# A change to a kernel

A Trainium2 kernel in raw Bass. Each change is traced through the code before it is run; then its result is given, and at the end why.

## The inputs

The reference program's inputs, by name, type and shape:

~~~text
L0_attn_x: float32 [4, 512, 256]
L0_attn_W_K: float32 [16, 128, 256]
L0_attn_W_Q: float32 [16, 128, 256]
L0_attn_W_V: float32 [16, 128, 256]
L0_attn_W_O: float32 [256, 2048]
L0_ffn_down_w: float32 [256, 128]
L0_ffn_down_b: float32 [128]
L0_ffn_up_w: float32 [128, 256]
L0_ffn_up_b: float32 [256]
L0_ffn_router_w: float32 [256, 8]
L0_ffn_router_b: float32 [8]
L0_ffn_shared_w1: float32 [128, 128]
L0_ffn_shared_b1: float32 [128]
L0_ffn_shared_w2: float32 [128, 128]
L0_ffn_shared_b2: float32 [128]
L0_ffn_core_w: float32 [256, 256]
L0_ffn_core_b: float32 [256]
L0_ffn_e0_w1: float32 [128, 128]
L0_ffn_e0_b1: float32 [128]
L0_ffn_e0_w2: float32 [128, 128]
L0_ffn_e0_b2: float32 [128]
L0_ffn_e1_w1: float32 [128, 256]
L0_ffn_e1_b1: float32 [256]
L0_ffn_e1_w2: float32 [256, 128]
L0_ffn_e1_b2: float32 [128]
L0_ffn_e2_w1: float32 [128, 384]
L0_ffn_e2_b1: float32 [384]
L0_ffn_e2_w2: float32 [384, 128]
L0_ffn_e2_b2: float32 [128]
L0_ffn_e3_w1: float32 [128, 512]
L0_ffn_e3_b1: float32 [512]
L0_ffn_e3_w2: float32 [512, 128]
L0_ffn_e3_b2: float32 [128]
L0_ffn_e4_w1: float32 [128, 128]
L0_ffn_e4_b1: float32 [128]
L0_ffn_e4_w2: float32 [128, 128]
L0_ffn_e4_b2: float32 [128]
L0_ffn_e5_w1: float32 [128, 256]
L0_ffn_e5_b1: float32 [256]
L0_ffn_e5_w2: float32 [256, 128]
L0_ffn_e5_b2: float32 [128]
L0_ffn_e6_w1: float32 [128, 384]
L0_ffn_e6_b1: float32 [384]
L0_ffn_e6_w2: float32 [384, 128]
L0_ffn_e6_b2: float32 [128]
L0_ffn_e7_w1: float32 [128, 512]
L0_ffn_e7_b1: float32 [512]
L0_ffn_e7_w2: float32 [512, 128]
L0_ffn_e7_b2: float32 [128]
L0_c: float32 [4, 256]
L0_wmod: float32 [256, 1536]
~~~

## The kernel

This version passes the check below. Parts that the changes do not touch are left out, as marked.

~~~python
from contextlib import ExitStack
import concourse.bass as bass
from concourse import mybir
F32 = mybir.dt.float32
F32R = mybir.dt.float32r
U32 = mybir.dt.uint32
ALU = mybir.AluOpType
ACT = mybir.ActivationFunctionType
AX = mybir.AxisListType
B, S, D, H, DH = 4, 512, 256, 16, 128
NU = B * H
NG = 4
HID = [128, 256, 384, 512, 128, 256, 384, 512]
NC = sum(HID) // 128
EXPERT = [e for e, h in enumerate(HID) for _ in range(h // 128)]
LAG = 3
EULER = 2.718281828459045
WARM = 56
INV = 1.0 / float(DH) ** 0.5
BIG = 3.0e38
F_W1, F_DOWN, F_CORE, F_SH1, F_SH2, F_UP, F_RT = 0, 2560, 2816, 3328, 3456, 3584, 3840
F_END = 3856
W2_END = NC * 128
C_ID, C_MASK, C_EXM, C_IOTA, C_COST, C_RB, C_ONE, C_END = 0, 128, 640, 800, 808, 816, 824, 832
B_DOWN, B_SH1, B_B1, B_SH2, B_END = 0, 1, 2, 22, 23
P_OFF = [0, 128, 384, 768]
S_AT = [(1, 0), (2, 256), (1, 128), (0, 0)]
S_ORDER = [(1, [0, 2]), (0, [3]), (2, [1])]
T_OFF = [0, 512, 1024, 896]
T_AT = [0, 0, 0, 384]
T_COLS = {0: (0, 512), 1: (512, 1024), 2: (1024, 1280)}
T_ORDER = [(2, [2]), (1, [1, 3]), (0, [0])]
def unit(u):
    return u // 16, (u % 16) // 4, u % 4
def attention_plan():
    pre, post = {}, {}
    def put(where, i, *events):
        where.setdefault(i, []).extend(events)
    put(post, 0, ("mg",), ("ms",), ("d0",))
    for b in (1, 2, 3):
        put(post, 3 * b - 3, ("lnp", b))
        put(pre, 3 * b - 2, ("lnn", b))
        put(post, 3 * b - 2, ("h", b, 0))
        put(post, 3 * b - 2 + (b > 1), ("h", b, 1))
    for n in range(4, 16):
        put(pre, 16 * (n // 4 - 1) + 5 + 2 * (n % 4), ("wh", n))
    for n in range(16, 20):
        put(pre, 34 + n, ("wh", n))
    for b in range(3):
        put(post, 53 + 4 * b, ("x2", b))
        put(pre, 54 + 4 * b, ("x2n", b))
        put(post, 54 + 4 * b, ("h2", b, 0))
        put(post, 55 + 4 * b, ("h2", b, 1))
    for b in range(2):
        put(post, 56 + 4 * b, ("r", b))
        put(post, 57 + 4 * b, ("ra", b))
        put(post, 58 + 4 * b, ("rb", b))
        put(post, 59 + 4 * b, ("wt", b))
    put(pre, 62, ("wh", 20), ("wh", 21))
    plan = [("mod0",), ("lnp", 0), ("wh", 0), ("mod",), ("lnn", 0), ("wh", 1), ("wh", 2), ("b1",),
            ("h", 0, 0), ("h", 0, 1), ("q", 0), ("k", 0), ("S", 0), ("q", 1), ("k", 1), ("norm", 0), ("wh", 3),
            ("v", 0, 0), ("v", 0, 1), ("T", 0)]
    for i in range(NU):
        if i + 1 < NU:
            plan.append(("S", i + 1))
        if i + 2 < NU:
            plan += [("q", i + 2), ("k", i + 2)]
        if i + 1 < NU:
            plan.append(("norm", i + 1))
        if i >= 2:
            plan.append(("wo", i // 2 - 1, i % 2))
        plan += pre.get(i, [])
        plan.append(("z", i))
        if i + 2 < NU:
            plan.append(("v", i // 2 + 1, i % 2))
        plan += post.get(i, [])
        if i + 1 < NU:
            plan.append(("T", i + 1))
        if i + 2 == NU:
            plan.append(("dn", 0))
    return plan
def ffn_plan():
    last = NU // 2 - 1
    at = {(0, 1): [("wh", 22), ("wo", last, 0), ("wo", last, 1), ("wl", 0), ("wl", 1), ("wl", 2), ("wl", 3)],
          (0, 3): [("x2", 3)], (0, 5): [("x2n", 3)], (0, 6): [("h2", 3, 0)], (0, 7): [("h2", 3, 1)],
          (0, 9): [("hs", 0, 0)], (0, 11): [("gx", 0, 0), ("hs", 0, 1)], (0, 12): [("r", 2)], (0, 13): [("gx", 0, 1)],
          (0, 15): [("dn", 1)], (0, 17): [("ra", 2)], (0, 18): [("dta", 0)], (0, 19): [("dta", 1)],
          (0, 20): [("dta", 2), ("dt",)], (1, 1): [("rb", 2)], (1, 12): [("wt", 2), ("r", 3)],
          (1, 17): [("ra", 3)], (1, 20): [("rb", 3)], (2, 12): [("wt", 3)]}
    for t in range(1, B):
        at[t, 7] = [("D", t - 1), ("o", t - 1)]
        at[t, 9] = [("up", t - 1, 0)]
        at[t, 11] = [("up", t - 1, 1)]
        for j, ev in ((13, ("hs", t, 0)), (15, ("gx", t, 0)), (15, ("hs", t, 1)), (17, ("gx", t, 1))):
            at.setdefault((t, j), []).append(ev)
        if t + 1 < B:
            at.setdefault((t, 19), []).append(("dn", t + 1))
    chunks = B * (NC + 1)
    plan = []
    for n in range(chunks + LAG):
        if n < chunks:
            plan.append(("w1", n))
        if n >= LAG:
            plan.append(("w2", n - LAG))
        plan += at.get(divmod(n, NC + 1), [])
        if n >= LAG and EXP_OF(n - LAG) != EXP_OF(n - LAG + 1):
            t, e = EXP_OF(n - LAG)
            plan.append(("acc", t, e))
            if e and 8 * t + e + 3 < 8 * B:
                plan.append(("wl", 8 * t + e + 3))
    plan += [("D", B - 1), ("o", B - 1), ("up", B - 1, 0), ("up", B - 1, 1)]
    return plan
def EXP_OF(n):
    t, j = divmod(n, NC + 1)
    return t, (0 if j == 0 else 1 + EXPERT[j - 1])
MISC = {"h": True, "q": True, "k": True, "v": True, "z": True, "wo": False, "h2": True, "r": False,
        "dn": True, "up": False, "wt": False, "D": False, "mg": False, "ms": False, "dt": False}
def build(nc, x, ct, wmod, wat, wfa, wfb, cst, bcol, b2, ub, cb, out, scr, scw):
    plan = attention_plan() + ffn_plan()
    use, rd = {}, {}
    for ev in plan:
        if ev[0] in MISC:
# ... lines 123 to 133 left out
    for ev in plan:
        if ev[0] in ("h", "h2"):
            wo_before[ev] = sum(1 for w in plan[:plan.index(ev)] if w[0] == "wo")
    with ExitStack() as ctx:
        def sb(name, cols, dt=F32, parts=128):
            return ctx.enter_context(nc.sbuf_tensor(name, [parts, cols], dt))
        def sem(name):
            return ctx.enter_context(nc.semaphore(name))
        hh, hl = sb("hh", 4096, F32R), sb("hl", 4096, F32R)
        W = [sb("W0", 8192, F32R), sb("W1", 8192, F32R)]
        X = sb("X", 4096)
        tmp = sb("tmp", 1024)
        fb = sb("fb", 1024)
        stage = sb("stage", 2048)
        cc = sb("cc", C_END)
        gab = sb("gab", 2048)
        bc = sb("bc", B_END)
        rows = sb("rows", 128 + 1024, parts=8)
        oub = sb("oub", 256)
        modt = sb("modt", 32)
        sil = sb("sil", 32)
        mv = sb("mv", 8 + 24)
        rs = sb("rs", 16)
        sm = sb("sm", 4)
# ... lines 158 to 160 left out
        rt = sb("rt", 256)
# ... lines 162 to 164 left out
        Dz = sb("Dz", 128, mybir.dt.bfloat16)
        Dm = sb("Dm", 128, parts=8)
        g0z = sb("g0z", 320, F32R)
        with ExitStack() as att:
            def sa(name, cols, dt=F32):
                return att.enter_context(nc.sbuf_tensor(name, [128, cols], dt))
# ... lines 171 to 174 left out
            PB = sa("PB", 1280)
        Gr = sb("Gr", 4096, F32R)
        ur = sb("ur", 2048, F32R)
        gxh, gxl = sb("gxh", 2048, F32R), sb("gxl", 2048, F32R)
        oh, ol = sb("oh", 512, F32R), sb("ol", 512, F32R)
        prod = sb("prod", 1024)
        G32 = sb("G32", 1024)
        u0 = sb("u0", 512)
        PS = [ctx.enter_context(nc.psum_tensor(f"S{n}", [128, 512], F32)) for n in range(3)]
        PT = [ctx.enter_context(nc.psum_tensor(f"T{n}", [128, 512], F32)) for n in range(2)] + [PS[2]]
        M = [ctx.enter_context(nc.psum_tensor(f"M{n}", [128, 512], F32)) for n in range(3)]
# ... lines 186 to 188 left out
        s_ct, s_wm, s_wm2, s_c, s_b, s_bc, s_g = (sem(n) for n in ("s_ct", "s_wm", "s_wm2", "s_c", "s_b", "s_bc", "s_g"))
# ... lines 190 to 192 left out
        mf, mh, me = sem("mf"), sem("mh"), sem("me")
        s_S, s_M, s_E, s_N, s_T = (sem(n) for n in ("s_S", "s_M", "s_E", "s_N", "s_T"))
        s_ph, s_pl = sem("s_ph"), sem("s_pl")
        s_v, s_a, s_mh = sem("s_v"), sem("s_a"), sem("s_mh")
        s_ve, s_r0, s_xn = sem("s_ve"), sem("s_r0"), sem("s_xn")
        s_lg, s_le, s_wg = sem("s_lg"), sem("s_le"), sem("s_wg")
        s_f1, s_gh, s_gl, s_o, s_ac = (sem(n) for n in ("s_f1", "s_gh", "s_gl", "s_o", "s_ac"))
        s_y, s_hs, s_xg, s_xl = (sem(n) for n in ("s_y", "s_hs", "s_xg", "s_xl"))
        s_g0, s_gz, s_dt, s_dc = (sem(n) for n in ("s_g0", "s_gz", "s_dt", "s_dc"))
        s_z = sem("s_z")
        s_pa, s_oc = sem("s_pa"), sem("s_oc")
        s_ws = [sem(f"s_ws{t}") for t in range(B)]
        s_wb = [sem(f"s_wb{n}") for n in range(4)]
        s_fin, s_out = sem("s_fin"), sem("s_out")
        def bank(ev):
            return M[use[ev] % 3]
        def hT(b, k):
            s = slice(b * 1024 + k * 512, b * 1024 + k * 512 + 512)
            return hh[:, s], hl[:, s]
        def hTc(b, k, c):
            s = slice(b * 1024 + k * 512 + c * 128, b * 1024 + k * 512 + c * 128 + 128)
            return hh[:, s], hl[:, s]
        def wt(slot, at, n):
            return W[slot][:, at:at + n], W[slot][:, 4096 + at:4096 + at + n]
        def zs(h):
            return zt[:, h * 1024:h * 1024 + 512], zt[:, h * 1024 + 512:h * 1024 + 1024]
        def u_at(t):
            o = (t % 2) * 1024
            return ur[:, o:o + 512], ur[:, o + 512:o + 1024]
        def gx_at(t, k):
            o = (t % 2) * 1024 + k * 512
            return gxh[:, o:o + 512], gxl[:, o:o + 512]
        def u32(t):
            return stage[:, 512:1024] if t else u0[:]
        def acc_at(t):
            return stage[:, 1024 + (t % 2) * 512:1536 + (t % 2) * 512]
        def Gs(n):
            o = (n % 4) * 1024
            return Gr[:, o:o + 512], Gr[:, o + 512:o + 1024]
        def wb_at(i):
            o = (i % 2) * 512
            return (gab if i % 4 < 2 else tmp)[:, o:o + 512]
        def wT(t):
            return rows[0:8, 128 + (t % 2) * 512:640 + (t % 2) * 512]
        def xn_at(ev):
            return stage[:, 0:1024] if ev[:2] in (("h2", 3), ("x2n", 3)) else tmp[:]
        def lane(pair, a, n):
            return pair[0][:, a:a + n], pair[1][:, a:a + n]
        def piece(n):
            if n < 16:
                return wat[n // 4][:, (n % 4) * 1024:(n % 4) * 1024 + 1024], (n // 4) % 2, (n % 4) * 1024, 1024
            if n < 20:
                a = (n - 16) * 1024
                w = min(1024, F_END - a)
                return wfa[:, a:a + w], 0, a, w
            a = (n - 20) * 1024
            w = min(1024, W2_END - a)
            return wfb[:, a:a + w], 1, a, w
        def piece_after(n):
            if n < 8:
                return None
            if n < 20:
                return ("wo", 8 * (n // 4) - 9, 1)
            return ("v", NU // 2 - 1, 1)
        block = ctx.enter_context(nc.Block())
        @block.sync
        def _(sp):
            def load(n):
                src, _, _, w = piece(n)
                sp.dma_start(stage[:, (n % 2) * 1024:(n % 2) * 1024 + w], src).then_inc(s_st[n % 2], 16)
            def load_x(b):
                sp.dma_start(X[:, b * 1024:b * 1024 + 1024], x[:, b * 1024:b * 1024 + 1024]).then_inc(s_x[b], 16)
            load_x(0)
            load(0)
            sp.dma_start(cc[:], cst).then_inc(s_c, 16)
            load(1)
            sp.dma_start(X[:, 2048:4096], wmod[:, 1024:3072]).then_inc(s_wm2, 16)
            load_x(1)
            for ev in plan:
                if ev[0] == "ms":
                    sp.wait_ge(mf, use[ev] + 1)
                    load_x(2)
                    load_x(3)
                elif ev[0] == "wh":
                    n = ev[1]
                    if n + 2 < 23:
                        sp.wait_ge(s_wl, n) if n else sp.wait_ge(s_wd, 1)
                        load(n + 2)
                elif ev[0] == "wt":
                    t = ev[1]
                    sp.wait_ge(me, use[ev] + 1)
                    sp.dma_start(scw[8 * t:8 * t + 8, :], wT(t)).then_inc(s_ws[t], 16)
                elif ev[0] == "wl":
                    i = ev[1]
                    sp.wait_ge(s_ws[i // 8], 16)
                    if i < 2:
                        sp.wait_ge(me, use[("wo", NU // 2 - 1, 1)] + 1)
                    elif i < 4:
                        sp.wait_ge(mf, use[("h2", 2, 1)] + 1)
                    else:
                        sp.wait_ge(s_ac, acc_no[divmod(i - 4, 8)[0], (i - 4) % 8 + 1] + 1)
                    sp.dma_start(wb_at(i), scw[i:i + 1, :].broadcast_to([128, 512])).then_inc(s_wb[i % 4], 16)
                elif ev[0] == "up" and ev[2] == 1:
                    t = ev[1]
                    sp.wait_ge(s_fin, 2 * t + 2)
                    sp.dma_start(out[:, t * 1024:t * 1024 + 1024],
                                 X[:, t * 1024:t * 1024 + 1024]).then_inc(s_out, 16)
            sp.wait_ge(s_out, 16 * B)
        @block.gpsimd
        def _(pool):
            pool.memset(rs[:, 12:16], -0.5).then_inc(s_mh, 1)
            pool.memset(ebase[:], float(EULER)).then_inc(s_mh, 1)
            pool.dma_start(bc[:], bcol).then_inc(s_bc, 16)
            pool.dma_start(rows[:, 0:128], b2).then_inc(s_b, 16)
            pool.dma_start(oub[:], ub.broadcast_to([128, 256])).then_inc(s_b, 16)
            pool.dma_start(gab[:, 0:256], cb.broadcast_to([128, 256])).then_inc(s_b, 16)
            ln_no = 0
            pool_chain = 0
            for ev in plan:
                if ev[0] in ("lnp", "x2"):
                    if ln_no == 0:
# ... lines 314 to 317 left out
                if ev[0] == "mg":
# ... lines 319 to 321 left out
                    pool.wait_ge(s_gd, 32)
                    flat = scr.rearrange("(o a) b n -> o (a b n)", o=1)
                    pool.dma_start(gab[:], flat.broadcast_to([128, 2048])).then_inc(s_g, 16)
                if ev[0] == "acc" and ev[2] > 0:
                    _, t, e = ev
                    i = 8 * t + e - 1
                    pool.wait_ge(s_ac, acc_no[(t, e)] + 1)
                    pool.wait_ge(s_pa, i) if i else None
                    pool.tensor_tensor(acc_at(t), acc_at(t), prod[:, (i % 2) * 512:(i % 2) * 512 + 512],
                                       ALU.add).then_inc(s_pa, 1)
                if ev[0] in ("r", "ra"):
                    pool.wait_ge(s_lg, 2 * ev[1] + (1 if ev[0] == "r" else 2))
                    dst, src = (rt[:, 64:96], rt[:, 32:64]) if ev[0] == "r" else (rt[:, 168:172], rt[:, 160:164])
                    w = 32 if ev[0] == "r" else 4
                    pool.tensor_tensor(dst, ebase[:, 0:w], src, ALU.pow).then_inc(s_le, 1)
                if ev[0] == "wh" and ev[1] >= 1:
                    n = ev[1]
# ... lines 339 to 343 left out
                if ev[0] == "wo":
# ... lines 345 to 349 left out
                    pool.tensor_tensor(X[:, a:a + 512], X[:, a:a + 512], fb[:, c2 * 512:c2 * 512 + 512],
                                       ALU.add).then_inc(s_y, 1)
                if ev[0] == "hs":
                    _, t, k = ev
                    pool.wait_ge(me, use[("h2", t, 1)] + 1)
                    pool.wait_ge(mf, use[("h2", 3, 1)] + 1)
                    a, l = hT(t, k)
                    pool.wait_ge(s_xg, 2 * t + k)
                    pool.tensor_tensor(stage[:, 0:512], a.bitcast(F32), l.bitcast(F32), ALU.add).then_inc(s_hs, 1)
                if ev[0] == "up":
                    _, t, c = ev
                    f = fb[:, c * 512:c * 512 + 512].rearrange("p (a n) -> p a n", a=2)
                    g = gab[:, 1024 + t * 256:1280 + t * 256].rearrange("p (a n) -> p a n", a=1)
                    y = X[:, t * 1024 + c * 512:t * 1024 + c * 512 + 512].rearrange("p (a n) -> p a n", a=2)
                    pool.wait_ge(me, use[ev] + 1)
                    pool.tensor_tensor(f, f, g.broadcast_to([128, 2, 256]), ALU.mult).then_inc(s_a, 1)
                    pool_chain += 1
                    pool.wait_ge(s_a, pool_chain)
                    pool.tensor_tensor(y, y, f, ALU.add).then_inc(s_fin, 1)
        @block.scalar
        def _(act):
            act.dma_start(sil[:, 0:8], ct).then_inc(s_ct, 16)
            act.dma_start(PB[:, 0:1024], wmod[:, 0:1024]).then_inc(s_wm, 16)
            def exps(u, ns):
                for n in ns:
                    bk, chunks = S_ORDER[n]
                    act.wait_ge(s_M, 3 * u + n + 1)
                    if u > 0 and n == 0:
                        act.wait_ge(s_N, u)
                    for i in chunks:
                        w = 128 * (i + 1)
                        a = S_AT[i][1]
                        ins = act.activation(PB[:, P_OFF[i]:P_OFF[i] + w], PS[bk][:, a:a + w], ACT.Exp,
                                             bias=nb[:, i:i + 1], scale=-1.0, accum_out=sm[:, i:i + 1])
                    ins.then_inc(s_E, 1)
            for ev in plan:
                kind = ev[0]
                if kind == "mod0":
                    act.wait_ge(s_ct, 16)
                    act.activation(sil[:, 8:16], sil[:, 0:8], ACT.Exp, scale=-1.0).then_inc(s_sil, 1)
                elif kind == "b1":
                    act.wait_ge(s_bc, 16)
                    act.activation(g0[:, 0:20], bc[:, B_B1:B_B1 + 20], ACT.Gelu).then_inc(s_g0, 1)
                    act.activation(sil[:, 24:32], sil[:, 0:8], ACT.Exp)
                elif kind == "wh":
                    n = ev[1]
                    _, slot, a, w = piece(n)
                    act.wait_ge(s_st[n % 2], 16 * (n // 2 + 1))
                    if piece_after(n):
                        act.wait_ge(mf, use[piece_after(n)] + 1)
                    act.copy(wt(slot, a, w)[0], stage[:, (n % 2) * 1024:(n % 2) * 1024 + w]).then_inc(s_wh, 1)
                elif kind in ("h", "h2"):
                    _, b, k = ev
# ... lines 403 to 464 left out
        def _(pe):
            def mm3(o, lhs, rhs, start, stop, **kw):
                pe.matmul(o, lhs[0], rhs[0], start=start, stop=False, **kw)
                pe.matmul(o, lhs[0], rhs[1], start=False, stop=False, **kw)
                return pe.matmul(o, lhs[1], rhs[0], start=False, stop=stop, **kw)
            pe.wait_ge(s_z, 1)
            for _ in range(WARM):
                pe.matmul(M[0][:, 0:128], Dz[:], Dz[:], start=True, stop=True)
            ln_no = 0
            for ev in plan:
                kind = ev[0]
                if kind in MISC:
                    m = use[ev]
                    o = bank(ev)
                    if m >= 3:
                        pe.wait_ge(me, m - 2)
                if kind == "mod":
                    pe.wait_ge(s_wm, 16)
                    pe.wait_ge(s_sil, 2)
                    wm = PB[:, 0:1024].rearrange("p (k n) -> p k n", k=2)
# ... lines 485 to 487 left out
                            ins = pe.matmul(PS[0][:, 4 * n:4 * n + 4], wm[:, k, 128 * n:128 * n + 128], sl[:, k, :],
                                            start=(k == 0), stop=(k == 1))
                    ins.then_inc(s_mod, 1)
                elif kind == "mg":
                    pe.wait_ge(s_wm2, 16)
                    wm = X[:, 2048:4096].rearrange("p (k n) -> p k n", k=2)
                    for k in range(2):
# ... lines 495 to 502 left out
                elif kind in ("h", "h2"):
                    _, b, k = ev
                    if k == 0:
                        pe.wait_ge(s_xn, ln_no + 1)
                        ln_no += 1
                    if m == 0:
                        pe.wait_ge(s_c, 16)
                    for c in range(4):
                        ins = pe.transpose(o[:, 128 * c:128 * c + 128],
                                           xn_at(ev)[:, 256 * c + 128 * k:256 * c + 128 * k + 128], ident)
# ... lines 513 to 612 left out
                elif kind == "w2":
                    n = ev[1]
                    t, j = divmod(n, NC + 1)
                    X_ = acc_no[EXP_OF(n)]
# ... lines 617 to 653 left out
                elif kind == "D":
                    t = ev[1]
                    pe.wait_ge(me, use[("wt", t)] + 1)
                    if t == 0:
                        pe.wait_ge(me, use[("dt",)] + 1)
                    pe.matmul(o[:], Dm[0:8, :], wT(t), start=True, stop=True).then_inc(mf, 1)
                elif kind == "up":
                    _, t, c2 = ev
                    pe.wait_ge(s_oc, t + 1)
                    pe.wait_ge(s_xl, 2 * t + 2)
                    for c in range(2):
# ... lines 665 to 673 left out
        def _(v):
            chain = [0]
            s_l = ctx.enter_context(nc.semaphore("s_l"))
            def link(ins):
                chain[0] += 1
                ins.then_inc(s_l, 1)
                v.wait_ge(s_l, chain[0])
            def bcast(ap, shape):
                return ap.broadcast_to(shape)
            def per(ap):
                return bcast(ap.rearrange("p (a n) -> p a n", n=1), [128, 4, 8])
            def stats(src, parts=4):
                for c in range(parts):
                    ins = v.bn_stats(mv[:, 8 + 6 * c:14 + 6 * c], src[:, 256 * c:256 * c + 256])
                link(ins)
                for c in range(parts):
                    ins = v.bn_aggr(mv[:, 2 * c:2 * c + 2], mv[:, 8 + 6 * c:14 + 6 * c])
                link(ins)
                v.tensor_scalar(rs[:, 0:4], mv[:, 1:8:2], 1e-5, None, ALU.add).then_inc(s_ve, 1)
            def normal(n, src, dst, parts=4):
                v.wait_ge(s_r0, n + 1)
                for c in range(parts):
                    ins = v.tensor_scalar(dst[:, 256 * c:256 * c + 256], src[:, 256 * c:256 * c + 256],
                                          mv[:, 2 * c:2 * c + 1], rs[:, 4 + c:5 + c], ALU.subtract, ALU.mult)
                ins.then_inc(s_xn, 1)
            def silu():
                v.wait_ge(s_ct, 16)
                v.wait_ge(s_sil, 1)
                link(v.tensor_scalar(sil[:, 16:24], sil[:, 8:16], 1.0, None, ALU.add))
                link(v.reciprocal(sil[:, 16:24], sil[:, 16:24]))
                v.tensor_tensor(sil[:, 16:24], sil[:, 16:24], sil[:, 0:8], ALU.mult).then_inc(s_sil, 1)
# ... lines 705 to 709 left out
            for ev in plan:
# ... lines 711 to 774 left out
                elif kind in ("q", "k", "v", "z"):
# ... lines 776 to 784 left out
                    else:
                        hi, lo = zs(ev[1] % 4)
                    v.tensor_tensor(lo, bank(ev)[:], hi.bitcast(F32), ALU.subtract).then_inc(me, 1)
                elif kind == "S":
                    u = ev[1]
                    if u > 0:
                        v.wait_ge(s_E, 3 * u)
                    for n, (bk, chunks) in enumerate(S_ORDER):
                        v.wait_ge(s_S, 3 * u + n + 1)
                        for i in chunks:
                            a, w = S_AT[i][1], 128 * (i + 1)
# ... lines 796 to 829 left out
                elif kind == "r":
                    b = ev[1]
                    v.wait_ge(mf, use[ev] + 1)
                    L = rt[:, 0:32]
# ... lines 834 to 836 left out
                    v.tensor_tensor(L3, bank(ev)[:, 0:32].rearrange("p (a n) -> p a n", a=4),
                                    bcast(rb, [128, 4, 8]), ALU.add).then_inc(me, 1)
                    v.wait_ge(me, use[ev] + 1)
                    link(v.tensor_tensor(L3, L3, bcast(co, [128, 4, 8]), ALU.subtract))
# ... lines 841 to 843 left out
                    v.tensor_tensor(e0.rearrange("p (a n) -> p a n", a=4), L3, per(mx), ALU.subtract)\
                     .then_inc(s_lg, 1)
                elif kind == "ra":
                    v.wait_ge(s_le, 2 * r_no + 1)
                    mx = rt[:, 96:100]
                    pr = rt[:, 64:96]
                    pr3 = pr.rearrange("p (a n) -> p a n", a=4)
# ... lines 851 to 862 left out
                    v.tensor_tensor(rt[:, 160:164], rt[:, 129:160:8], rt[:, 128:160:8], ALU.subtract)\
                     .then_inc(s_lg, 1)
                elif kind == "rb":
                    b = ev[1]
                    v.wait_ge(s_le, 2 * r_no + 2)
                    idx = rt[:, 0:32]
                    io = cc[:, C_IOTA:C_IOTA + 8].rearrange("p (a n) -> p a n", a=1)
                    ee, ga_, gb_ = rt[:, 168:172], rt[:, 172:176], rt[:, 176:180]
# ... lines 871 to 902 left out
                elif kind == "wt":
# ... lines 904 to 906 left out
                    elif ev[1] >= 2:
                        v.wait_ge(s_ws[ev[1] - 2], 16)
                        v.wait_ge(mf, use[("D", ev[1] - 2)] + 1)
                    v.tensor_copy(wT(ev[1]), bank(ev)[0:8, :]).then_inc(me, 1)
                elif kind == "D":
                    t = ev[1]
                    v.wait_ge(s_pa, 8 * t + 8)
                    v.wait_ge(mf, use[ev] + 1)
                    v.tensor_tensor(acc_at(t), acc_at(t), bank(ev)[:], ALU.add).then_inc(me, 1)
                elif kind == "acc":
                    _, t, e = ev
                    n = acc_no[(t, e)]
                    v.wait_ge(s_o, n + 1)
                    if e == 0:
                        if t == 0:
                            v.wait_ge(s_wl, 21)
                        if t >= 2:
                            v.wait_ge(s_oc, t - 1)
                        v.tensor_scalar(acc_at(t), PT[n % 2][:], 0.1, bc[:, B_SH2:B_SH2 + 1], ALU.mult,
                                        ALU.add).then_inc(s_ac, 1)
                    else:
                        i = 8 * t + e - 1
                        v.wait_ge(s_wb[i % 4], 16 * (i // 4 + 1))
                        if i >= 2:
                            v.wait_ge(s_pa, i - 1)
                        v.tensor_tensor(prod[:, (i % 2) * 512:(i % 2) * 512 + 512], PT[n % 2][:], wb_at(i),
                                        ALU.mult).then_inc(s_ac, 1)
                elif kind == "o":
                    t = ev[1]
                    v.wait_ge(me, use[("D", t)] + 1)
                    if t:
                        v.wait_ge(mf, use[("up", t - 1, 1)] + 1)
                    link(v.tensor_copy(oh[:], acc_at(t)))
                    v.tensor_tensor(ol[:], acc_at(t), oh[:].bitcast(F32), ALU.subtract).then_inc(s_oc, 1)
                elif kind == "dn":
                    v.wait_ge(mh, rd[ev] + 1)
# ... lines 943 to 961 left out
                elif kind == "up":
                    _, t, c2 = ev
                    v.wait_ge(mf, use[ev] + 1)
                    if t:
                        v.wait_ge(s_fin, 2 * t - 1 + c2)
                    f = fb[:, 512 * c2:512 * c2 + 512].rearrange("p (a n) -> p a n", a=2)
                    ob = oub[:].rearrange("p (a n) -> p a n", a=1)
                    v.tensor_tensor(f, bank(ev)[:].rearrange("p (a n) -> p a n", a=2), bcast(ob, [128, 2, 256]),
                                    ALU.add).then_inc(me, 1)
def kernel(**inputs):
    import numpy as np
    import concourse.bacc as bacc
    from concourse.bass_utils import run_bass_kernel_spmd
    A = {k: np.asarray(v) for k, v in inputs.items()}
    f = "L0_ffn_"
    def rowsplit(w):
        k = w.shape[0] // 128
        return w.reshape(k, 128, -1).transpose(1, 0, 2).reshape(128, -1)
    def perhead(w):
        return w.reshape(4, 4, 128, 2, 128).transpose(0, 4, 3, 1, 2).reshape(4, 128, 1024)
    wo = A["L0_attn_W_O"].reshape(256, 4, 4, 128).transpose(1, 3, 2, 0).reshape(4, 128, 1024)
    wat = np.concatenate([perhead(A["L0_attn_W_Q"]), perhead(A["L0_attn_W_K"]), perhead(A["L0_attn_W_V"]), wo], 2)
    wfa = np.concatenate([A[f"{f}e{e}_w1"] for e in range(8)] +
                         [rowsplit(A[f + "down_w"]), rowsplit(A[f + "core_w"]), A[f + "shared_w1"],
                          A[f + "shared_w2"], A[f + "up_w"], rowsplit(A[f + "router_w"])], 1)
    wfb = np.concatenate([rowsplit(A[f"{f}e{e}_w2"]) for e in range(8)], 1)
    b1 = np.concatenate([A[f"{f}e{e}_b1"].reshape(-1, 128).T for e in range(8)], 1)
    bcol = np.concatenate([A[f + "down_b"][:, None], A[f + "shared_b1"][:, None], b1,
                           A[f + "shared_b2"][:, None]], 1)
    b2 = np.stack([A[f"{f}e{e}_b2"] for e in range(8)])
    cst = np.zeros((128, C_END), np.float32)
    cst[:, C_ID:C_ID + 128] = np.eye(128)
    cst[:, C_MASK + 384:C_MASK + 512] = np.where(np.tril(np.ones((128, 128))) > 0, 0, -1e10)
    for c, e in enumerate(EXPERT):
        cst[:, C_EXM + 8 * c:C_EXM + 8 * c + 8] = np.arange(8) != e
    cst[:, C_IOTA:C_IOTA + 8] = np.arange(8)
    cst[:, C_COST:C_COST + 8] = np.float32(1e-7) * (np.array(HID, np.float32) * 256)
    cst[:, C_ONE:C_ONE + 8] = 1
    cst[:, C_RB:C_RB + 8] = A[f + "router_b"][None]
    wm = A["L0_wmod"]
    wm = np.concatenate([wm[:, 0:768], wm[:, 1280:1536], wm[:, 768:1280]], 1)
    ins = {
        "x": rowsplit(A["L0_attn_x"].reshape(2048, 256)),
        "ct": rowsplit(np.ascontiguousarray(A["L0_c"].T)),
        "wmod": np.concatenate([rowsplit(wm[:, 0:512]), rowsplit(wm[:, 512:])], 1),
        "wat": wat, "wfa": wfa, "wfb": wfb, "cst": cst, "bcol": bcol, "b2": b2,
        "ub": A[f + "up_b"][None], "cb": A[f + "core_b"][None],
    }
    nc = bacc.Bacc("TRN2", target_bir_lowering=False, num_devices=1)
    arrays, aps = {}, {}
    for name, a in ins.items():
        arrays["in_" + name] = np.ascontiguousarray(a)
        aps[name] = nc.dram_tensor("in_" + name, a.shape, F32, kind="ExternalInput").ap()
    out = nc.dram_tensor("out_0", (128, 4096), F32, kind="ExternalOutput").ap()
    scr = nc.dram_tensor("scr", (2, 4, 256), F32, kind="Internal").ap()
    scw = nc.dram_tensor("scw", (8 * B, 512), F32, kind="Internal").ap()
    build(nc, **aps, out=out, scr=scr, scw=scw)
    r = run_bass_kernel_spmd(nc, [arrays], core_ids=[0])
    y = np.asarray(r.results[0]["out_0"])
    return y.reshape(128, 16, 256).transpose(1, 0, 2).reshape(4, 512, 256)
~~~

## The check

Each version is built for the chip and then run in the instruction-level simulator with its race detector on. The run must end, and the outputs must be finite and agree with the reference within bounds. A version can fail by a data race, a semaphore race, a deadlock, NaN or inf, wrong values, a read of memory that it has not written, or a refusal by the build. The simulator fills memory that was never written with NaN and refuses most reads of bytes that still belong to an earlier tile. The race detector takes semaphore waits and drains, with what follows from them, as order. Queue order serves between TensorE's matmuls and transposes, except in the row-tile case below; on another engine it does not order a compute instruction's write after an earlier compute instruction's read, whatever the distance. It also counts as data races, when nothing orders them, two engines on one PSUM bank and 32-partition quadrant, reads included; two matmuls from different row tiles of one tiling mode into one bank and quadrant; and two Pool instructions in which different Q7 cores both read or both write the same 16 partitions, the cores being counted from each operand's start partition. A wait on an engine's compute instruction covers its earlier compute instructions. Most reads of SBUF or PSUM bytes last written under another tensor's name are refused, padding included.

## Change 1, to the kernel above

~~~diff
--- before.py
+++ after.py
@@ -15,7 +15,7 @@
 EXPERT = [e for e, h in enumerate(HID) for _ in range(h // 128)]
 LAG = 3
 EULER = 2.718281828459045
-WARM = 56
+WARM = 56, 4, 24
 INV = 1.0 / float(DH) ** 0.5
 BIG = 3.0e38
 F_W1, F_DOWN, F_CORE, F_SH1, F_SH2, F_UP, F_RT = 0, 2560, 2816, 3328, 3456, 3584, 3840
@@ -52,13 +52,13 @@
         put(post, 54 + 4 * b, ("h2", b, 0))
         put(post, 55 + 4 * b, ("h2", b, 1))
     for b in range(2):
-        put(post, 56 + 4 * b, ("r", b))
+        put(post, 56 + 4 * b, ("r", b), *[("rp", b, c) for c in range(4)])
         put(post, 57 + 4 * b, ("ra", b))
         put(post, 58 + 4 * b, ("rb", b))
         put(post, 59 + 4 * b, ("wt", b))
     put(pre, 62, ("wh", 20), ("wh", 21))
-    plan = [("mod0",), ("lnp", 0), ("wh", 0), ("mod",), ("lnn", 0), ("wh", 1), ("wh", 2), ("b1",),
-            ("h", 0, 0), ("h", 0, 1), ("q", 0), ("k", 0), ("S", 0), ("q", 1), ("k", 1), ("norm", 0), ("wh", 3),
+    plan = [("b1",), ("mod0",), ("lnp", 0), ("wh", 0), ("wh", 1), ("lnn", 0), ("mod",),
+            ("h", 0, 0), ("h", 0, 1), ("wh", 2), ("q", 0), ("k", 0), ("S", 0), ("q", 1), ("k", 1), ("norm", 0), ("wh", 3),
             ("v", 0, 0), ("v", 0, 1), ("T", 0)]
     for i in range(NU):
         if i + 1 < NU:
@@ -73,9 +73,9 @@
         plan.append(("z", i))
         if i + 2 < NU:
             plan.append(("v", i // 2 + 1, i % 2))
-        plan += post.get(i, [])
         if i + 1 < NU:
             plan.append(("T", i + 1))
+        plan += post.get(i, [])
         if i + 2 == NU:
             plan.append(("dn", 0))
     return plan
@@ -83,18 +83,28 @@
     last = NU // 2 - 1
     at = {(0, 1): [("wh", 22), ("wo", last, 0), ("wo", last, 1), ("wl", 0), ("wl", 1), ("wl", 2), ("wl", 3)],
           (0, 3): [("x2", 3)], (0, 5): [("x2n", 3)], (0, 6): [("h2", 3, 0)], (0, 7): [("h2", 3, 1)],
-          (0, 9): [("hs", 0, 0)], (0, 11): [("gx", 0, 0), ("hs", 0, 1)], (0, 12): [("r", 2)], (0, 13): [("gx", 0, 1)],
-          (0, 15): [("dn", 1)], (0, 17): [("ra", 2)], (0, 18): [("dta", 0)], (0, 19): [("dta", 1)],
-          (0, 20): [("dta", 2), ("dt",)], (1, 1): [("rb", 2)], (1, 12): [("wt", 2), ("r", 3)],
-          (1, 17): [("ra", 3)], (1, 20): [("rb", 3)], (2, 12): [("wt", 3)]}
+          (0, 9): [("hs", 0, 0)], (0, 11): [("gx", 0, 0), ("hs", 0, 1)], (0, 13): [("gx", 0, 1)],
+          (0, 14): [("r", 2)], (0, 15): [("dn", 1)], (0, 18): [("dta", 0)], (0, 19): [("dta", 1)],
+          (0, 20): [("dta", 2), ("dt",)], (1, 6): [("D", 0)], (1, 12): [("wt", 2)], (1, 14): [("r", 3)],
+          (2, 12): [("wt", 3)]}
+    def put(t, j, *events):
+        at.setdefault((t, j), []).extend(events)
+    for t in range(2):
+        for c in range(4):
+            put(t, 16 + c, ("rp", t + 2, c))
+        put(t + 1, 1, ("ra", t + 2))
+        put(t + 1, 3, ("rb", t + 2))
     for t in range(1, B):
-        at[t, 7] = [("D", t - 1), ("o", t - 1)]
-        at[t, 9] = [("up", t - 1, 0)]
-        at[t, 11] = [("up", t - 1, 1)]
-        for j, ev in ((13, ("hs", t, 0)), (15, ("gx", t, 0)), (15, ("hs", t, 1)), (17, ("gx", t, 1))):
-            at.setdefault((t, j), []).append(ev)
+        put(t, 2, ("D", t), ("xb", t - 1))
+        put(t, 6, ("o", t - 1))
+        put(t, 8, ("up", t - 1, 0))
+        put(t, 10, ("up", t - 1, 1))
+        put(t, 11, ("hs", t, 0))
+        put(t, 13, ("gx", t, 0), ("hs", t, 1))
+        put(t, 15, ("gx", t, 1))
         if t + 1 < B:
-            at.setdefault((t, 19), []).append(("dn", t + 1))
+            put(t, 17, ("dn", t + 1))
+    put(B - 1, 18, ("xb", B - 1))
     chunks = B * (NC + 1)
     plan = []
     for n in range(chunks + LAG):
@@ -108,13 +118,14 @@
             plan.append(("acc", t, e))
             if e and 8 * t + e + 3 < 8 * B:
                 plan.append(("wl", 8 * t + e + 3))
-    plan += [("D", B - 1), ("o", B - 1), ("up", B - 1, 0), ("up", B - 1, 1)]
+    plan += [("o", B - 1), ("up", B - 1, 0), ("up", B - 1, 1)]
     return plan
 def EXP_OF(n):
     t, j = divmod(n, NC + 1)
     return t, (0 if j == 0 else 1 + EXPERT[j - 1])
 MISC = {"h": True, "q": True, "k": True, "v": True, "z": True, "wo": False, "h2": True, "r": False,
         "dn": True, "up": False, "wt": False, "D": False, "mg": False, "ms": False, "dt": False}
+OWN = [("acc", B - 1, 8)]
 def build(nc, x, ct, wmod, wat, wfa, wfb, cst, bcol, b2, ub, cb, out, scr, scw):
     plan = attention_plan() + ffn_plan()
     use, rd = {}, {}
@@ -151,7 +162,7 @@
         rows = sb("rows", 128 + 1024, parts=8)
         oub = sb("oub", 256)
         modt = sb("modt", 32)
-        sil = sb("sil", 32)
+        sil = sb("sil", 24)
         mv = sb("mv", 8 + 24)
         rs = sb("rs", 16)
         sm = sb("sm", 4)
@@ -178,6 +189,7 @@
         gxh, gxl = sb("gxh", 2048, F32R), sb("gxl", 2048, F32R)
         oh, ol = sb("oh", 512, F32R), sb("ol", 512, F32R)
         prod = sb("prod", 1024)
+        gob = sb("gob", 256)
         G32 = sb("G32", 1024)
         u0 = sb("u0", 512)
         PS = [ctx.enter_context(nc.psum_tensor(f"S{n}", [128, 512], F32)) for n in range(3)]
@@ -200,6 +212,8 @@
         s_y, s_hs, s_xg, s_xl = (sem(n) for n in ("s_y", "s_hs", "s_xg", "s_xl"))
         s_g0, s_gz, s_dt, s_dc = (sem(n) for n in ("s_g0", "s_gz", "s_dt", "s_dc"))
         s_z = sem("s_z")
+        s_xb = sem("s_xb")
+        s_id = sem("s_id")
         s_pa, s_oc = sem("s_pa"), sem("s_oc")
         s_ws = [sem(f"s_ws{t}") for t in range(B)]
         s_wb = [sem(f"s_wb{n}") for n in range(4)]
@@ -264,8 +278,9 @@
                 sp.dma_start(X[:, b * 1024:b * 1024 + 1024], x[:, b * 1024:b * 1024 + 1024]).then_inc(s_x[b], 16)
             load_x(0)
             load(0)
-            sp.dma_start(cc[:], cst).then_inc(s_c, 16)
+            sp.dma_start(cc[:, 0:128], cst[:, 0:128]).then_inc(s_id, 16)
             load(1)
+            sp.dma_start(cc[:, 128:], cst[:, 128:]).then_inc(s_c, 16)
             sp.dma_start(X[:, 2048:4096], wmod[:, 1024:3072]).then_inc(s_wm2, 16)
             load_x(1)
             for ev in plan:
@@ -292,12 +307,12 @@
                     else:
                         sp.wait_ge(s_ac, acc_no[divmod(i - 4, 8)[0], (i - 4) % 8 + 1] + 1)
                     sp.dma_start(wb_at(i), scw[i:i + 1, :].broadcast_to([128, 512])).then_inc(s_wb[i % 4], 16)
-                elif ev[0] == "up" and ev[2] == 1:
-                    t = ev[1]
-                    sp.wait_ge(s_fin, 2 * t + 2)
-                    sp.dma_start(out[:, t * 1024:t * 1024 + 1024],
-                                 X[:, t * 1024:t * 1024 + 1024]).then_inc(s_out, 16)
-            sp.wait_ge(s_out, 16 * B)
+                elif ev[0] == "up" and (ev[2] == 1 or ev[1] == B - 1):
+                    _, t, c = ev
+                    sp.wait_ge(s_fin, 2 * t + c + 1)
+                    s = slice(t * 1024 + 512 * c * (t == B - 1), t * 1024 + 512 * (c + 1))
+                    sp.dma_start(out[:, s], X[:, s]).then_inc(s_out, 16)
+            sp.wait_ge(s_out, 16 * (B + 1))
         @block.gpsimd
         def _(pool):
             pool.memset(rs[:, 12:16], -0.5).then_inc(s_mh, 1)
@@ -307,7 +322,6 @@
             pool.dma_start(oub[:], ub.broadcast_to([128, 256])).then_inc(s_b, 16)
             pool.dma_start(gab[:, 0:256], cb.broadcast_to([128, 256])).then_inc(s_b, 16)
             ln_no = 0
-            pool_chain = 0
             for ev in plan:
                 if ev[0] in ("lnp", "x2"):
                     if ln_no == 0:
@@ -322,17 +336,19 @@
                     pool.wait_ge(s_gd, 32)
                     flat = scr.rearrange("(o a) b n -> o (a b n)", o=1)
                     pool.dma_start(gab[:], flat.broadcast_to([128, 2048])).then_inc(s_g, 16)
-                if ev[0] == "acc" and ev[2] > 0:
+                if ev[0] == "acc" and ev[2] > 0 and ev not in OWN:
                     _, t, e = ev
                     i = 8 * t + e - 1
                     pool.wait_ge(s_ac, acc_no[(t, e)] + 1)
                     pool.wait_ge(s_pa, i) if i else None
                     pool.tensor_tensor(acc_at(t), acc_at(t), prod[:, (i % 2) * 512:(i % 2) * 512 + 512],
                                        ALU.add).then_inc(s_pa, 1)
-                if ev[0] in ("r", "ra"):
-                    pool.wait_ge(s_lg, 2 * ev[1] + (1 if ev[0] == "r" else 2))
-                    dst, src = (rt[:, 64:96], rt[:, 32:64]) if ev[0] == "r" else (rt[:, 168:172], rt[:, 160:164])
-                    w = 32 if ev[0] == "r" else 4
+                if ev[0] in ("rp", "ra"):
+                    pool.wait_ge(s_lg, 2 * ev[1] + (1 if ev[0] == "rp" else 2))
+                    if ev[0] == "rp":
+                        w, dst, src = 8, rt[:, 64 + 8 * ev[2]:72 + 8 * ev[2]], rt[:, 32 + 8 * ev[2]:40 + 8 * ev[2]]
+                    else:
+                        w, dst, src = 4, rt[:, 168:172], rt[:, 160:164]
                     pool.tensor_tensor(dst, ebase[:, 0:w], src, ALU.pow).then_inc(s_le, 1)
                 if ev[0] == "wh" and ev[1] >= 1:
                     n = ev[1]
@@ -356,16 +372,24 @@
                     a, l = hT(t, k)
                     pool.wait_ge(s_xg, 2 * t + k)
                     pool.tensor_tensor(stage[:, 0:512], a.bitcast(F32), l.bitcast(F32), ALU.add).then_inc(s_hs, 1)
-                if ev[0] == "up":
+                if ev[0] == "xb":
+                    t = ev[1]
+                    g = gab[:, 1024 + t * 256:1280 + t * 256]
+                    if t:
+                        pool.wait_ge(s_xb, 2 * t)
+                    pool.wait_ge(s_xn, B + t + 1)
+                    pool.wait_ge(s_g, 16)
+                    pool.tensor_tensor(gob[:], oub[:], g, ALU.mult).then_inc(s_xb, 1)
+                    pool.wait_ge(s_xb, 2 * t + 1)
+                    y = X[:, t * 1024:t * 1024 + 1024].rearrange("p (a n) -> p a n", a=4)
+                    gg = gob[:].rearrange("p (a n) -> p a n", a=1)
+                    pool.tensor_tensor(y, y, gg.broadcast_to([128, 4, 256]), ALU.add).then_inc(s_xb, 1)
+                if ev[0] == "up" and ev[1] < B - 1:
                     _, t, c = ev
-                    f = fb[:, c * 512:c * 512 + 512].rearrange("p (a n) -> p a n", a=2)
-                    g = gab[:, 1024 + t * 256:1280 + t * 256].rearrange("p (a n) -> p a n", a=1)
-                    y = X[:, t * 1024 + c * 512:t * 1024 + c * 512 + 512].rearrange("p (a n) -> p a n", a=2)
+                    y = X[:, t * 1024 + c * 512:t * 1024 + c * 512 + 512]
+                    pool.wait_ge(s_xb, 2 * t + 2)
                     pool.wait_ge(me, use[ev] + 1)
-                    pool.tensor_tensor(f, f, g.broadcast_to([128, 2, 256]), ALU.mult).then_inc(s_a, 1)
-                    pool_chain += 1
-                    pool.wait_ge(s_a, pool_chain)
-                    pool.tensor_tensor(y, y, f, ALU.add).then_inc(s_fin, 1)
+                    pool.tensor_tensor(y, y, fb[:, c * 512:c * 512 + 512], ALU.add).then_inc(s_fin, 1)
         @block.scalar
         def _(act):
             act.dma_start(sil[:, 0:8], ct).then_inc(s_ct, 16)
@@ -390,7 +414,6 @@
                 elif kind == "b1":
                     act.wait_ge(s_bc, 16)
                     act.activation(g0[:, 0:20], bc[:, B_B1:B_B1 + 20], ACT.Gelu).then_inc(s_g0, 1)
-                    act.activation(sil[:, 24:32], sil[:, 0:8], ACT.Exp)
                 elif kind == "wh":
                     n = ev[1]
                     _, slot, a, w = piece(n)
@@ -468,8 +491,10 @@
                 pe.matmul(o, lhs[0], rhs[1], start=False, stop=False, **kw)
                 return pe.matmul(o, lhs[1], rhs[0], start=False, stop=stop, **kw)
             pe.wait_ge(s_z, 1)
-            for _ in range(WARM):
-                pe.matmul(M[0][:, 0:128], Dz[:], Dz[:], start=True, stop=True)
+            def warm(n):
+                for _ in range(n):
+                    pe.matmul(PT[0][:, 0:128], Dz[:], Dz[:], start=True, stop=True)
+            warm(WARM[0])
             ln_no = 0
             for ev in plan:
                 kind = ev[0]
@@ -478,7 +503,9 @@
                     o = bank(ev)
                     if m >= 3:
                         pe.wait_ge(me, m - 2)
-                if kind == "mod":
+                if kind == "wh" and ev[1] == 2:
+                    warm(WARM[2])
+                elif kind == "mod":
                     pe.wait_ge(s_wm, 16)
                     pe.wait_ge(s_sil, 2)
                     wm = PB[:, 0:1024].rearrange("p (k n) -> p k n", k=2)
@@ -488,6 +515,7 @@
                             ins = pe.matmul(PS[0][:, 4 * n:4 * n + 4], wm[:, k, 128 * n:128 * n + 128], sl[:, k, :],
                                             start=(k == 0), stop=(k == 1))
                     ins.then_inc(s_mod, 1)
+                    warm(WARM[1])
                 elif kind == "mg":
                     pe.wait_ge(s_wm2, 16)
                     wm = X[:, 2048:4096].rearrange("p (k n) -> p k n", k=2)
@@ -506,7 +534,7 @@
                         pe.wait_ge(s_xn, ln_no + 1)
                         ln_no += 1
                     if m == 0:
-                        pe.wait_ge(s_c, 16)
+                        pe.wait_ge(s_id, 16)
                     for c in range(4):
                         ins = pe.transpose(o[:, 128 * c:128 * c + 128],
                                            xn_at(ev)[:, 256 * c + 128 * k:256 * c + 128 * k + 128], ident)
@@ -844,7 +872,7 @@
                     v.tensor_tensor(e0.rearrange("p (a n) -> p a n", a=4), L3, per(mx), ALU.subtract)\
                      .then_inc(s_lg, 1)
                 elif kind == "ra":
-                    v.wait_ge(s_le, 2 * r_no + 1)
+                    v.wait_ge(s_le, 5 * r_no + 4)
                     mx = rt[:, 96:100]
                     pr = rt[:, 64:96]
                     pr3 = pr.rearrange("p (a n) -> p a n", a=4)
@@ -864,7 +892,7 @@
                      .then_inc(s_lg, 1)
                 elif kind == "rb":
                     b = ev[1]
-                    v.wait_ge(s_le, 2 * r_no + 2)
+                    v.wait_ge(s_le, 5 * r_no + 5)
                     idx = rt[:, 0:32]
                     io = cc[:, C_IOTA:C_IOTA + 8].rearrange("p (a n) -> p a n", a=1)
                     ee, ga_, gb_ = rt[:, 168:172], rt[:, 172:176], rt[:, 176:180]
@@ -910,9 +938,15 @@
                     v.tensor_copy(wT(ev[1]), bank(ev)[0:8, :]).then_inc(me, 1)
                 elif kind == "D":
                     t = ev[1]
-                    v.wait_ge(s_pa, 8 * t + 8)
-                    v.wait_ge(mf, use[ev] + 1)
-                    v.tensor_tensor(acc_at(t), acc_at(t), bank(ev)[:], ALU.add).then_inc(me, 1)
+                    if t == 0:
+                        v.wait_ge(s_pa, 8)
+                        v.wait_ge(mf, use[ev] + 1)
+                        v.tensor_tensor(acc_at(t), acc_at(t), bank(ev)[:], ALU.add).then_inc(me, 1)
+                    else:
+                        v.wait_ge(mf, use[ev] + 1)
+                        if t >= 2:
+                            v.wait_ge(s_oc, t - 1)
+                        v.tensor_scalar(acc_at(t), bank(ev)[:], bc[:, B_SH2:B_SH2 + 1], None, ALU.add).then_inc(me, 1)
                 elif kind == "acc":
                     _, t, e = ev
                     n = acc_no[(t, e)]
@@ -920,10 +954,12 @@
                     if e == 0:
                         if t == 0:
                             v.wait_ge(s_wl, 21)
-                        if t >= 2:
-                            v.wait_ge(s_oc, t - 1)
-                        v.tensor_scalar(acc_at(t), PT[n % 2][:], 0.1, bc[:, B_SH2:B_SH2 + 1], ALU.mult,
-                                        ALU.add).then_inc(s_ac, 1)
+                            v.tensor_scalar(acc_at(t), PT[n % 2][:], 0.1, bc[:, B_SH2:B_SH2 + 1], ALU.mult,
+                                            ALU.add).then_inc(s_ac, 1)
+                        else:
+                            v.wait_ge(me, use[("D", t)] + 1)
+                            v.scalar_tensor_tensor(out=acc_at(t), in0=PT[n % 2][:], scalar=0.1, in1=acc_at(t),
+                                                   op0=ALU.mult, op1=ALU.add).then_inc(s_ac, 1)
                     else:
                         i = 8 * t + e - 1
                         v.wait_ge(s_wb[i % 4], 16 * (i // 4 + 1))
@@ -931,10 +967,18 @@
                             v.wait_ge(s_pa, i - 1)
                         v.tensor_tensor(prod[:, (i % 2) * 512:(i % 2) * 512 + 512], PT[n % 2][:], wb_at(i),
                                         ALU.mult).then_inc(s_ac, 1)
+                        if ev in OWN:
+                            v.wait_ge(s_ac, n + 1)
+                            v.wait_ge(s_pa, i)
+                            link(v.tensor_tensor(acc_at(t), acc_at(t), prod[:, (i % 2) * 512:(i % 2) * 512 + 512],
+                                                 ALU.add))
                 elif kind == "o":
                     t = ev[1]
-                    v.wait_ge(me, use[("D", t)] + 1)
-                    if t:
+                    if t == 0:
+                        v.wait_ge(me, use[("D", t)] + 1)
+                    else:
+                        if t < B - 1:
+                            v.wait_ge(s_pa, 8 * t + 8)
                         v.wait_ge(mf, use[("up", t - 1, 1)] + 1)
                     link(v.tensor_copy(oh[:], acc_at(t)))
                     v.tensor_tensor(ol[:], acc_at(t), oh[:].bitcast(F32), ALU.subtract).then_inc(s_oc, 1)
@@ -964,10 +1008,16 @@
                     v.wait_ge(mf, use[ev] + 1)
                     if t:
                         v.wait_ge(s_fin, 2 * t - 1 + c2)
-                    f = fb[:, 512 * c2:512 * c2 + 512].rearrange("p (a n) -> p a n", a=2)
-                    ob = oub[:].rearrange("p (a n) -> p a n", a=1)
-                    v.tensor_tensor(f, bank(ev)[:].rearrange("p (a n) -> p a n", a=2), bcast(ob, [128, 2, 256]),
-                                    ALU.add).then_inc(me, 1)
+                    fbuf = fb[:, 512 * c2:512 * c2 + 512]
+                    f = fbuf.rearrange("p (a n) -> p a n", a=2)
+                    g = gab[:, 1024 + t * 256:1280 + t * 256].rearrange("p (a n) -> p a n", a=1)
+                    v.tensor_tensor(f, bank(ev)[:].rearrange("p (a n) -> p a n", a=2), bcast(g, [128, 2, 256]),
+                                    ALU.mult).then_inc(me, 1)
+                    if t == B - 1:
+                        v.wait_ge(me, use[ev] + 1)
+                        v.wait_ge(s_xb, 2 * t + 2)
+                        y = X[:, t * 1024 + c2 * 512:t * 1024 + c2 * 512 + 512]
+                        v.tensor_tensor(y, y, fbuf, ALU.add).then_inc(s_fin, 1)
 def kernel(**inputs):
     import numpy as np
     import concourse.bacc as bacc
~~~

### Trace

1. Hunks in order.
- `WARM` becomes `56, 4, 24`.
- `("rp", b, c)` events are added. `b1`, `mod`, `wh 1` and `wh 2` move. `T` goes ahead of `post`.
- In the FFN plan `D 0` is at (1,6), `D t` for t≥1 at (t,2), and `xb` is new. `o`, `up`, `hs`, `gx`, `dn`, `r`, `ra`, `rb` shift.
- The last `D` leaves the tail. `OWN` names acc(3,8).
- `sil` shrinks to 24; `gob`, `s_xb` and `s_id` are new.
- The `cc` load is split, and the output DMAs become five.
- Pool: `rp` is four 8-wide pows, `xb` adds oub·g into X, and `up` is one add.
- ACT loses the spare Exp. PE warms into T0, and `h` waits `s_id`.
- DVE: `s_le` counts, `D`, `acc` e=0, the OWN add, `o` and `up`.

2. Warm matmuls. They write `PT[0][:, 0:128]` at the start, after `mod`, and at `wh 2`, which comes after `h 0 0`/`h 0 1`. Could they hit live data? The first `T` event in the plan follows, and the printed `mod` output is in `PS[0]`. TensorE writes keep their order, so no printed access conflicts.

3. Constants. `cc[:, 0:128]` counts on `s_id` and `cc[:, 128:]` on `s_c`, one DMA each, so neither count is shared. PE's former `s_c` wait also ordered mask readers that follow `h`. Other `s_c` waits are in omitted lines and stay open. The order from `modt` to the readers of `h` is also in omitted lines.

4. Removed Exp. It wrote sil[:,24:32]; printed users stop at column 24. `b1` waits only for `s_bc`, a Pool DMA issued without a wait on ACT. No cycle arises.

5. Router counts. Each b gives `s_le` four `rp` and one `ra` increment. For b=0 DVE waits 4 then 5; b=1: 9, 10; b=3: 19, 20. Pool waits `s_lg` 2b+1 and 2b+2, both DVE increments. The four slices 64+8c cover 64:96. This agrees.

6. `xb` on Pool. t=0: no `s_xb` wait, `s_xn>=5`, gob written (1), wait 1, X added (2). t=3: wait 6, `s_xn>=8`, then 7, wait 7, then 8. There are four `lnn` and four `x2n`, so `s_xn` reaches 8, and `normal` has read X by then. Who orders the `oub` DMA before the Pool read? The printed lines show no `s_b` wait; the users of `s_b` are omitted.

7. `s_fin` now has two producers. Pool gives 1 to 6 and DVE gives 7 and 8. Could DVE's increment for up(3,0) meet SP's wait for 6? DVE first executes `v.wait_ge(s_xb, 2 * t + 2)`, which is 8. That increment comes from `xb 3` at (3,18), behind Pool's up(2,1) at (3,10). A wait on that instruction covers the earlier ones, so the sixth increment precedes the seventh. SP waits 2, 4, 6, 7, 8, five DMAs, and `16 * (B + 1)` is 80. This closes.

8. Accumulator. `D 1` writes stage[:,1536:2048] and acc(1,0) waits `me` for it. Its operands are one PSUM tensor and one SBUF tensor, a legal pair. `D 2` reuses the slot of t=0 after `s_oc>=1`, and `D 3` after 2. `o 1` waits `s_pa` 16 and `o 2` waits 24. acc(3,8) has i=31: Pool's total is 31, DVE waits 31, adds, and `link` orders it before `o 3`. This closes.

9. `wT` reuse. `wt 2` at (1,12) waits `mf` of `D 0` at (1,6). `wt 3` at (2,12) waits `mf` of `D 1` at (1,2). Both come earlier in the plan, so no deadlock.

10. `D` on PE. The lines are `pe.wait_ge(me, use[("wt", t)] + 1)`, then `if t == 0: pe.wait_ge(me, use[("dt",)] + 1)`, then `pe.matmul(o[:], Dm[0:8, :], wT(t), ...)`. The guard serves only t=0. Formerly `D 0` was the first `D`. Now `D 1` at n=23 runs before `D 0` at n=27. What orders its read of `Dm` behind the `dt` evacuation?

11. The general wait `me >= m-2`. `dt` is at (0,20), n=20. At n=21 there are no `at` events. At n=22 come `ra 2` and nothing in `MISC`. At n=23 comes `D 1`. So use[D 1] = use[dt]+1. The wait asks `me >= use[dt]-1`, while the `dt` evacuation takes `me` to use[dt]+1. It falls two short. use[wt 1] lies in the attention plan, earlier still, so that wait is weaker.

12. Another path through `acc`? EXP_OF(17) to EXP_OF(20) are all expert 8, so n=20, 21 and 22 have no `acc`. acc(0,8) belongs to n-LAG=20, hence n=23, and is appended after the `at` events of n=23. No `s_ac` increment lies between `dt` and `D 1` in DVE's order.

13. The remaining PE work between them is w1 21, 22, 23 and w2 18, 19, 20. Their waits are omitted. Chunk 20's w1 event precedes `dt` in the plan. Only a wait on later DVE work, such as a chunk 21 split, could order `Dm` by accident. The printed guard for `Dm` is the t=0 one, and it was written as the explicit edge for this operand.

14. What would happen in time? PE runs about three chunks between `dt` and `D 1`, so DVE has probably written `Dm` by then. The value may well be right, yet the edge from DVE's write to PE's read is missing, and the engines are unsynchronised without a semaphore (the Trainium skill, "Trainium Architecture — The Big Picture").

15. Weighing. The `s_fin` hand-over, the new accumulator seed and the router counts close. The oub, mask and modt orders rest on omitted lines. The strongest fault is `D 1` reading `Dm` without the `dt` wait: all printed waits fall short, and it holds on every schedule unless an omitted chunk wait covers it. It is met as an SBUF data race, ahead of any wrong value. The forecast is a data race.

Verdict before the run: it fails with a data race (chance of passing: 22 in 100).

### Result

The version failed with a data race.

~~~text
RaceCondition: Single-core race (core 0)
READ(Dm) without proper synchronization with prior op WRITE(Dm) which is DVE instruction #1590, but this READ is only synchronized with DVE instructions through #1589.
Prior Instruction I-12211 : DVE TensorCopy wait:S[mf]>=346 out=[dt.float32@Dm_set:[[128, 8], [1, 128]]] in=[dt.float32@M0_set+128:[[512, 8], [1, 128]]]  update:S[me]++1
Current Instruction I-8917 :  PE Matmult wait:S[me]>=339 out=[dt.float32@M1_set:[[512, 128], [1, 512]]] in=[dt.float32@rows_set+640:[[1152, 8], [1, 512]], dt.float32@Dm_set:[[128, 8], [1, 128]]] start_tensor_calc=True stop_tensor_calc=True tile_size=(32, 128) tile_position=(0, 0)  update:S[mf]++1
~~~

## Trying a fix

Steps 10 and 11 found this. The message's Matmult is `D 1` reading `Dm` with `me` >= 339, the `wt` wait; the write is the `dt` TensorCopy, DVE #1590. PE is ordered only through #1589, because `if t == 0:` withholds the `dt` wait from the first `D`.

~~~diff
--- before.py
+++ after.py
@@ -683,6 +683,5 @@
                     t = ev[1]
                     pe.wait_ge(me, use[("wt", t)] + 1)
-                    if t == 0:
-                        pe.wait_ge(me, use[("dt",)] + 1)
+                    pe.wait_ge(me, use[("dt",)] + 1)
                     pe.matmul(o[:], Dm[0:8, :], wT(t), start=True, stop=True).then_inc(mf, 1)
                 elif kind == "up":
~~~

Every `D` now waits for `me` to reach use[dt]+1, the increment of the copy that writes `Dm`. `dt` precedes `D 1` in the plan for both engines, so the wait brings no cycle and changes no count. The remaining risk is a later fault that the first one hid: `xb` reads `oub` on Pool, and the order behind `s_b` rests on omitted lines. The printed counts for `s_xb`, `s_pa` and `s_fin` close, so passing is likelier. Chance of passing: 85 in 100.

The patched version passed the check.

The run confirms that the unconditional `dt` wait removes the reported race and that no second fault fails the check; the patched version was not run on a chip. The patch cures the fault. It gives up only a `D 1` that starts before `Dm` is written, and keeps the rest of the change. For later `D` events the wait is already met on PE. The forecast's doubt about `oub` rested on left-out lines, and the check reports no fault there.

## Why change 1 failed

The rule comes from the check: a read on another engine than the write needs a wait or a drain, or what follows from one, that covers the write. Before the change `D 0` was the first `D`; its guarded wait came earlier on PE and so covered every later `D`. The Trainium skill's architecture page calls unsynchronised access to the same memory a real hazard, so a chip could read an unfinished `Dm`. The roughly three chunks between may hide it; not run.

The trace in hindsight. The forecast of a data race was right. Steps 10 and 11 decided it. The message bears out that the `wt` wait, `me` >= 339, is too low: the copy waits for `mf` >= 346, so use[dt] is 345 and the copy takes `me` to 346. The general wait of step 11 is not in the message. Step 12's ordering also holds. Step 13 left the omitted chunk waits open; the message settles that PE's order stops one DVE instruction before the write. Step 14's view that the value may be right is a guess about timing. The doubts of step 3 about the mask readers and `modt`, and of step 6 about `oub`, rest on left-out lines. The patched version adds no wait for them and passes, so the check finds no fault there.

To carry over. When a plan is reordered, look for waits guarded by an index such as `t == 0`. Check that this iteration still comes first on its engine, or that another wait covers the iterations now ahead of it, since they may have relied on its wait.
